# First full version: one-core relational graph-attention layer with residual layer norm, hand-synchronised over five engines

A Trainium2 kernel in raw Bass, reviewed for correctness before it was run.

## The reference

~~~python
import numpy as np
import jax
import jax.numpy as jnp
def _softmax(x, axis=-1):
    return jax.nn.softmax(x, axis=axis)
def _gelu(x):
    return jax.nn.gelu(x, approximate=True)
def _silu(x):
    return jax.nn.silu(x)
def _sigmoid(x):
    return jax.nn.sigmoid(x)
def _layernorm(x, axis=-1, eps=1e-05):
    m = jnp.mean(x, axis=axis, keepdims=True)
    v = jnp.var(x, axis=axis, keepdims=True)
    return (x - m) / jnp.sqrt(v + eps)
def _scatter_add(tgt, idx, src, axis=0):
    return tgt.at[idx].add(src)
def _segment_sum(src, seg, n):
    return jax.ops.segment_sum(src, seg, n)
kernel_name = 'mk_gnn_resnorm_d1_gnn_r32_f15448'
def setup_inputs(seed: int=0):
    np.random.seed(seed)
    _w = jnp.asarray
    def _rec_inputs():
        import jax
        import jax.numpy as jnp
        _gk = jax.random.key(seed)
        x = -0.0001126 + 1 * jax.random.normal(jax.random.fold_in(_gk, 1), (3125, 256), jnp.float32)
        src = jax.random.randint(jax.random.fold_in(_gk, 2), (50000,), 0, 3125, jnp.int32)
        dst = jax.random.randint(jax.random.fold_in(_gk, 3), (50000,), 0, 3125, jnp.int32)
        _o = jnp.argsort(dst, stable=True)
        src = src[_o]
        dst = dst[_o]
        edge_type_8 = jax.random.randint(jax.random.fold_in(_gk, 12), (50000,), 0, 8, jnp.int32)
        return (x, src, dst, edge_type_8)
    x, src, dst, edge_type_8 = _rec_inputs()
    def _L0_gnn_setup():
        import jax, jax.numpy as jnp
        import numpy as np
        N, E, R, H, D = (30000, 9375, 8, 8, 32)
        IN_F = 256
        NEG_SLOPE = 0.2
        key = jax.random.key(seed)
        k = jax.random.split(key, 6)
        x = jax.random.normal(k[0], (N, IN_F), dtype=jnp.float32)
        W = jax.random.normal(k[1], (R, H * D, IN_F), dtype=jnp.float32) * 0.05
        attn_src = jax.random.normal(k[2], (H, D), dtype=jnp.float32) * 0.1
        attn_dst = jax.random.normal(k[3], (H, D), dtype=jnp.float32) * 0.1
        edge_index = jax.random.randint(k[4], (2, E), 0, N, dtype=jnp.int64) if jax.config.read('jax_enable_x64') else jax.random.randint(k[4], (2, E), 0, N, dtype=jnp.int32)
        edge_type = jax.random.randint(k[5], (E,), 0, R, dtype=edge_index.dtype)
        return dict(x=x, W=W, attn_src=attn_src, attn_dst=attn_dst, edge_index=edge_index, edge_type=edge_type)
    _L0_gnn_all = _L0_gnn_setup()
    _L0_gnn_in = {k: v for k, v in _L0_gnn_all.items() if k in ('W', 'attn_src', 'attn_dst')}
    del _L0_gnn_all
    return {'x': x, 'src': src, 'dst': dst, 'edge_type_8': edge_type_8, 'L0_gnn_W': _L0_gnn_in['W'], 'L0_gnn_attn_src': _L0_gnn_in['attn_src'], 'L0_gnn_attn_dst': _L0_gnn_in['attn_dst']}
def reference(x, src, dst, edge_type_8, L0_gnn_W, L0_gnn_attn_src, L0_gnn_attn_dst):
    import jax
    import jax.numpy as jnp
    def _L0_gnn_ref(x, W, attn_src, attn_dst, edge_index, edge_type):
        import jax, jax.numpy as jnp
        import numpy as np
        N, E, R, H, D = (30000, 9375, 8, 8, 32)
        IN_F = 256
        NEG_SLOPE = 0.2
        n = x.shape[0]
        r = W.shape[0]
        h, d = attn_src.shape
        h_all = jnp.einsum('nf,rof->rno', x, W).reshape(r, n, h, d)
        src, dst = (edge_index[0], edge_index[1])
        h_src = h_all[edge_type, src]
        h_dst = h_all[edge_type, dst]
        scores = jnp.einsum('ehd,hd->eh', h_src, attn_src) + jnp.einsum('ehd,hd->eh', h_dst, attn_dst)
        scores = jnp.where(scores > 0, scores, NEG_SLOPE * scores)
        amax = jnp.maximum(jax.ops.segment_max(scores, dst, num_segments=n), 0.0)
        w = jnp.exp(scores - amax[dst])
        denom = jax.ops.segment_sum(w, dst, num_segments=n) + 1e-12
        w = w / denom[dst]
        msg = h_src * w[..., None]
        out = jax.ops.segment_sum(msg, dst, num_segments=n)
        return out.reshape(n, h * d)
    edge_index = jnp.stack([src, dst])
    x = _layernorm(x + _L0_gnn_ref(x, L0_gnn_W, L0_gnn_attn_src, L0_gnn_attn_dst, edge_index, edge_type_8), axis=-1)
    return x
_drawn_inputs = setup_inputs
def setup_inputs(seed=0):
    import zlib
    import numpy as np
    out = dict(_drawn_inputs(seed))
    spreads = {}
    factors = {}
    for name, (base, spread) in spreads.items():
        noise = np.random.default_rng([zlib.crc32(name.encode()), seed]).standard_normal(out[name].shape)
        drawn = base * np.exp(spread * noise) if base else spread * noise
        out[name] = jnp.asarray(drawn.astype(out[name].dtype))
    for name, factor in factors.items():
        out[name] = (out[name] * factor).astype(out[name].dtype)
    return out
~~~

## The kernel

A first version; none has passed the check yet.

The kernel builds a DRAM table holding each node's eight relation projections plus source scores, and a smaller table of destination scores. It then walks the sorted edges along a merge path of 100 groups by 25 node windows, which gives 124 steps. Each quad of four steps is gathered, scored, given a segment maximum by a forward and a backward scan, weighted by exp, and reduced per node with a one-hot matmul. Steps of one window are merged with a running-max rescale, and a last pass divides, adds x and normalises.

~~~python
import numpy as np
N, F = 3125, 256
R, H, D = 8, 8, 32
E = 50000
NEG_SLOPE = 0.2
DENOM_EPS = 1e-12
LN_EPS = 1e-5
P = 128
KT = F // P
WINDOWS = -(-N // P)
TAIL = N - (WINDOWS - 1) * P
EP = 125
T = 4
GE = EP * T
GROUPS = E // GE
STEPS = GROUPS - 1 + WINDOWS
Q = 4
QUADS = STEPS // Q
SLOTS = 3
ROW = F + H
GROW = ROW + H
PRE = 5
PAD = 32
BIG = 1e30
assert GROUPS * GE == E and QUADS * Q == STEPS and PRE * WINDOWS == STEPS + 1
assert (QUADS - 1) % SLOTS == 0 and WINDOWS % 2 == 1
def gnn_kernel(nc, x, src, dst, etype, W, attn_src, attn_dst, out):
    import concourse.bass as bass
    from concourse import mybir
    from contextlib import ExitStack
    ALU = mybir.AluOpType
    ACT = mybir.ActivationFunctionType
    F32 = mybir.dt.float32
    I32 = mybir.dt.int32
    AXX = mybir.AxisListType.X
    ds = bass.ds
    with ExitStack() as ctx:
        def sb(name, shape, dt=F32):
            return ctx.enter_context(nc.sbuf_tensor(name, shape, dt))
        def ps(name, shape):
            return ctx.enter_context(nc.psum_tensor(name, shape, F32))
        def sem(name):
            return ctx.enter_context(nc.semaphore(name))
        def dram(name, shape, dt=F32):
            return nc.dram_tensor(name, shape, dt, kind="Internal").ap()
        table = dram("table", [N * R, ROW])
        rec_d = dram("rec_d", [GROUPS, EP, T * 4], I32)
        brk_d = dram("brk_d", [GROUPS, 2 * GE])
        dstrow_d = dram("dstrow_d", [GROUPS, GE])
        sdst_d = dram("sdst_d", [WINDOWS, P, H * R])
        acc_d = dram("acc_d", [STEPS, P, ROW])
        big = sb("big", [P, SLOTS * Q * T * GROW])
        G = big[0:EP, :].rearrange("p (z c w) -> p z c w", z=SLOTS, w=GROW)
        Wnat = big[:, 0:16 * F].rearrange("p (a f) -> p a f", a=2 * R)
        WT = big[:, 16 * F:16 * F + KT * R * F].rearrange("p (k n) -> p k n", k=KT)
        ident = sb("ident", [P, P])
        ones = sb("ones", [P, P])
        headsel = sb("headsel", [P, 2, H])
        attn_col = sb("attn_col", [P, 2, 2])
        Bd = sb("Bd", [P, 2, 2 * H])
        A = sb("A", [P, KT, 2 * H * R])
        iota_row = sb("iota_row", [P, P], I32)
        iota_col = sb("iota_col", [P, 1], I32)
        pcol = sb("pcol", [P, 1])
        dstE = sb("dstE", [GROUPS, GE], I32)
        srcE = sb("srcE", [GROUPS, GE], I32)
        typE = sb("typE", [GROUPS, GE], I32)
        recE = sb("recE", [GROUPS, GE, 4], I32)
        neE = sb("neE", [GROUPS, GE])
        brkE = sb("brkE", [GROUPS, 2, GE])
        dstF = sb("dstF", [GROUPS, GE])
        wlast = sb("wlast", [GROUPS, 1], I32)
        wlastF = sb("wlastF", [GROUPS, 1])
        glast = sb("glast", [GROUPS, 1])
        cmp = sb("cmp", [GROUPS, STEPS + WINDOWS])
        cnt = sb("cnt", [P, STEPS + WINDOWS])
        win = sb("win", [P, STEPS])
        win128 = sb("win128", [P, STEPS])
        node = sb("node", [P, STEPS])
        keep = sb("keep", [P, STEPS])
        gtab = sb("gtab", [1, STEPS], I32)
        wtab = sb("wtab", [1, STEPS], I32)
        ltab = sb("ltab", [1, WINDOWS], I32)
        xin = sb("xin", [P, 2, F])
        xT = sb("xT", [P, 2, KT, P])
        sdo = sb("sdo", [P, 2, H * R])
        hbuf = sb("hbuf", [P, 2, R, ROW])
        drow = sb("drow", [P, PRE, GE])
        sdw = sb("sdw", [P, PRE, H * R])
        ohT = sb("ohT", [P, 2, GE])
        rec = sb("rec", [EP, STEPS, T, 4], I32)
        idx = sb("idx", [EP, SLOTS, Q * T], I32)
        rmask = sb("rmask", [EP, 2, T, R])
        sdm = sb("sdm", [EP, 2, T * H, R])
        sdS = sb("sdS", [EP, STEPS, T, H])
        sraw = sb("sraw", [EP, T * Q, H])
        s4 = sb("s4", [EP, T, Q, PAD])
        sT = sb("sT", [P, GE])
        fwd = sb("fwd", [P, GE])
        mT = sb("mT", [P, GE])
        brk = sb("brk", [P, 2, 2, GE])
        dif = sb("dif", [EP, T * Q, H])
        onehot = sb("onehot", [EP, 2, T, P])
        M = sb("M", [P, 2, H])
        dab = sb("dab", [P, 2 * H])
        eab = sb("eab", [P, 2 * H])
        accS = sb("accS", [P, 2, ROW])
        tsum = sb("tsum", [P, ROW])
        fin = sb("fin", [P, 2, ROW])
        xres = sb("xres", [P, 2, F])
        rden = sb("rden", [P, 2, H])
        y = sb("y", [P, 2, F])
        st = sb("st", [P, 2, 6])
        mv = sb("mv", [P, 2, 2])
        sd_ = sb("sd_", [P, 2, 1])
        o = sb("o", [P, 2, F])
        eps = sb("eps", [P, 1])
        psX = [ps(f"psX{b}", [P, 512]) for b in range(2)]
        psH = [ps(f"psH{b}", [P, 512]) for b in range(4)]
        psS = ps("psS", [P, 512])
        psD = ps("psD", [P, 512])
        psE = [psS, psD]
        psT, psM = psH[0], psH[1]
        psP = [psH[2], psH[3]]
        edges_in, w_in, attn_in = sem("edges_in"), sem("w_in"), sem("attn_in")
        consts0, consts = sem("consts0"), sem("consts")
        prep = sem("prep")
        rec_out = sem("rec_out")
        cnt_mm, tabs = sem("cnt_mm"), sem("tabs")
        bd_made = sem("bd_made")
        wt_mm, wt_out = sem("wt_mm"), sem("wt_out")
        a_mm, a_out = sem("a_mm"), sem("a_out")
        x_in = [sem(f"x_in{b}") for b in range(2)]
        xt_mm, xt_out = sem("xt_mm"), sem("xt_out")
        sc_mm, sc_out = sem("sc_mm"), sem("sc_out")
        sd_st = [sem(f"sd_st{b}") for b in range(2)]
        h_mm, h_out = sem("h_mm"), sem("h_out")
        h_st = [sem(f"h_st{b}") for b in range(2)]
        drow_in = [sem(f"drow_in{b}") for b in range(PRE)]
        rec_in = [sem(f"rec_in{b}") for b in range(PRE)]
        oht, rm_made, sd_mm, sdm_made, sd_done = sem("oht"), sem("rm_made"), sem("sd_mm"), sem("sdm_made"), sem("sd_done")
        idx_made = sem("idx_made")
        gath = [[sem(f"gath{z}_{g}") for g in range(Q)] for z in range(SLOTS)]
        zeroed = sem("zeroed")
        sraw_made, s4_made = sem("sraw_made"), sem("s4_made")
        sT_mm, sT_out = sem("sT_mm"), sem("sT_out")
        brk_in = [sem(f"brk_in{b}") for b in range(2)]
        fwd_made, mT_made, m_mm = sem("fwd_made"), sem("mT_made"), sem("m_mm")
        dif_made, w_made, first_made = sem("dif_made"), sem("w_made"), sem("first_made")
        oh_made, msg_made, p_mm = sem("oh_made"), sem("msg_made"), sem("p_mm")
        mnew, dab_made, eab_made = sem("mnew"), sem("dab_made"), sem("eab_made")
        t1, t2, acc_made = sem("t1"), sem("t2"), sem("acc_made")
        acc_st = [sem(f"acc_st{b}") for b in range(2)]
        fin_in = [sem(f"fin_in{b}") for b in range(2)]
        ne_made, last_made, cols_made = sem("ne_made"), sem("last_made"), sem("cols_made")
        cmp_made, win_made, pcol_made = sem("cmp_made"), sem("win_made"), sem("pcol_made")
        stats_made, mv_made, rstd_made = sem("stats_made"), sem("mv_made"), sem("rstd_made")
        root_made, mean_made, o_made = sem("root_made"), sem("mean_made"), sem("o_made")
        o_st = [sem(f"o_st{b}") for b in range(2)]
        block = ctx.enter_context(nc.Block())
        SWEEPS = (WINDOWS - 1) // 2
        @block.sync
        def _(sp):
            sp.dma_start(dstE[:, :], dst.rearrange("(g e) -> g e", g=GROUPS)).then_inc(edges_in, 16)
            sp.dma_start(srcE[:, :], src.rearrange("(g e) -> g e", g=GROUPS)).then_inc(edges_in, 16)
            sp.dma_start(typE[:, :], etype.rearrange("(g e) -> g e", g=GROUPS)).then_inc(edges_in, 16)
            for r in range(R):
                sp.dma_start(Wnat[:, 2 * r:2 * r + 2, :], W[r].rearrange("(a o) f -> o a f", a=2)).then_inc(w_in, 16)
            sp.wait_ge(prep, 7)
            sp.dma_start(rec_d.rearrange("g p c -> g (p c)"), recE[:, :, :].rearrange("g e c -> g (e c)")).then_inc(rec_out, 16)
            sp.dma_start(brk_d, brkE[:, :, :].rearrange("g a e -> g (a e)")).then_inc(rec_out, 16)
            sp.dma_start(dstrow_d, dstF[:, :]).then_inc(rec_out, 16)
            sp.wait_ge(rec_out, 48)
            sp.wait_ge(tabs, 7)
            for b, n in ((0, SWEEPS + 1), (1, SWEEPS)):
                sp.wait_ge(sd_st[b], 16 * n)
            def stage(s, j, cond):
                g = sp.value_load(gtab[0:1, ds(s, 1)], min_val=0, max_val=GROUPS - 1)
                if cond is not None:
                    sp.wait_ge(oht, cond)
                    sp.wait_ge(sd_mm, cond)
                sp.dma_start(rec[:, ds(s, 1), :, :].rearrange("p a t c -> p (a t c)"),
                             rec_d[ds(g, 1), :, :].rearrange("a p c -> p (a c)")).then_inc(rec_in[j], 16)
                sp.dma_start(drow[:, j, :], dstrow_d[ds(g, 1), :].to_broadcast([P, GE])).then_inc(drow_in[j], 16)
                w = sp.value_load(wtab[0:1, ds(s, 1)], min_val=0, max_val=WINDOWS - 1)
                sp.dma_start(sdw[:, j, :], sdst_d[ds(w, 1), :, :].rearrange("a p c -> p (a c)")).then_inc(drow_in[j], 16)
            for j in range(PRE):
                stage(j, j, None)
            with sp.Fori(1, WINDOWS - 1) as i:
                for j in range(PRE):
                    stage(i * PRE + j, j, i * PRE + j + 1 - PRE)
            for j in range(PRE - 1):
                s = (WINDOWS - 1) * PRE + j
                stage(s, j, s + 1 - PRE)
            def breaks(q, b):
                for g_ in range(Q):
                    g = sp.value_load(gtab[0:1, ds(q * Q + g_, 1)], min_val=0, max_val=GROUPS - 1)
                    sp.dma_start(brk[g_ * PAD:g_ * PAD + H, b, :, :].rearrange("p a e -> p (a e)"),
                                 brk_d[ds(g, 1), :].to_broadcast([H, 2 * GE])).then_inc(brk_in[b], 16)
            def store_acc(s, b):
                sp.wait_ge(acc_made, s + 3)
                sp.dma_start(acc_d[ds(s, 1), :, :].rearrange("a p c -> p (a c)"), accS[:, b, :]).then_inc(acc_st[b], 16)
            sp.wait_ge(zeroed, 2)
            breaks(0, 0)
            breaks(1, 1)
            for g_ in range(Q):
                store_acc(g_, g_ % 2)
            with sp.Fori(0, (QUADS - 3) // 2) as i:
                for b in range(2):
                    q = i * 2 + b + 2
                    sp.wait_ge(mT_made, q - 1)
                    breaks(q, b)
                    for g_ in range(Q):
                        store_acc((q - 1) * Q + g_, g_ % 2)
            sp.wait_ge(mT_made, QUADS - 2)
            breaks(QUADS - 1, (QUADS - 1) % 2)
            for s in range((QUADS - 2) * Q, STEPS):
                store_acc(s, s % 2)
            for b in range(2):
                sp.wait_ge(acc_st[b], 16 * STEPS // 2)
            def load_fin(w, b, rows):
                last = sp.value_load(ltab[0:1, ds(w, 1)], min_val=0, max_val=STEPS - 1)
                sp.dma_start(fin[:, b, :], acc_d[ds(last, 1), :, :].rearrange("a p c -> p (a c)")).then_inc(fin_in[b], 16)
                sp.dma_start(xres[0:rows, b, :], x[ds(w * P, rows), :]).then_inc(fin_in[b], 16)
            def store_out(w, b, rows):
                sp.wait_ge(o_made, w + 1)
                sp.dma_start(out[ds(w * P, rows), :], o[0:rows, b, :]).then_inc(o_st[b], 16)
            load_fin(0, 0, P)
            load_fin(1, 1, P)
            with sp.Fori(0, SWEEPS - 1) as i:
                for b in range(2):
                    store_out(i * 2 + b, b, P)
                    load_fin(i * 2 + b + 2, b, P)
            store_out(WINDOWS - 3, 0, P)
            load_fin(WINDOWS - 1, 0, TAIL)
            store_out(WINDOWS - 2, 1, P)
            store_out(WINDOWS - 1, 0, TAIL)
            sp.wait_ge(o_st[0], 16 * (SWEEPS + 1))
            sp.wait_ge(o_st[1], 16 * SWEEPS)
        @block.gpsimd
        def _(pool):
            nc.gpsimd.memset(ident[:, :], 0.0).then_inc(consts0, 1)
            nc.gpsimd.memset(headsel[:, :, :], 1.0).then_inc(consts0, 1)
            nc.gpsimd.iota(iota_row[:, :], pattern=[[1, P]], base=0, channel_multiplier=0).then_inc(consts, 1)
            nc.gpsimd.iota(iota_col[:, :], pattern=[[1, 1]], base=0, channel_multiplier=1).then_inc(consts, 1)
            nc.gpsimd.memset(ones[:, :], 1.0).then_inc(consts, 1)
            pool.wait_ge(consts0, 2)
            nc.gpsimd.affine_select(out=ident[:, :], in_=ident[:, :], compare_op=ALU.not_equal, fill=1.0,
                                    base=0, pattern=[[-1, P]], channel_multiplier=1).then_inc(consts, 1)
            nc.gpsimd.affine_select(out=headsel[:, :, :], in_=headsel[:, :, :], compare_op=ALU.is_ge, fill=0.0,
                                    base=0, pattern=[[P, 2], [-D, H]], channel_multiplier=1).then_inc(consts0, 1)
            pool.wait_ge(consts0, 3)
            nc.gpsimd.affine_select(out=headsel[:, :, :], in_=headsel[:, :, :], compare_op=ALU.is_ge, fill=0.0,
                                    base=D - 1, pattern=[[-P, 2], [D, H]], channel_multiplier=-1).then_inc(consts, 1)
            for j, n in ((0, WINDOWS), (1, WINDOWS), (2, WINDOWS), (3, WINDOWS), (4, WINDOWS - 1)):
                pool.wait_ge(rec_in[j], 16 * n)
            for b, n in ((0, SWEEPS + 1), (1, SWEEPS)):
                pool.wait_ge(h_st[b], 16 * n)
            def gather(q, z, cond, n=None):
                if n is not None:
                    for g in range(Q):
                        pool.wait_ge(gath[z][g], n)
                nc.gpsimd.tensor_copy(idx[:, z, :].rearrange("p (g t) -> p g t", g=Q),
                                      rec[:, ds(q * Q, Q), :, 0]).then_inc(idx_made, 1)
                pool.wait_ge(idx_made, q + 1)
                pool.nop(nofuse=True)
                for g in range(Q):
                    if cond is not None:
                        pool.wait_ge(p_mm, cond + g)
                        pool.nop(nofuse=True)
                    for t in range(T):
                        nc.gpsimd.indirect_dma_start(G[:, z, g * T + t, 0:ROW], None, table,
                                                     bass.IndirectOffsetOnAxis(ap=idx[:, z, g * T + t:g * T + t + 1], axis=0)).then_inc(gath[z][g], 16)
            for z in range(SLOTS):
                gather(z, z, None)
            with pool.Fori(1, QUADS // SLOTS) as i:
                for z in range(SLOTS):
                    gather(i * SLOTS + z, z, (i * SLOTS + z - SLOTS) * Q + 1, i * 16 * T)
            gather(QUADS - 1, 0, (QUADS - 1 - SLOTS) * Q + 1, (QUADS // SLOTS) * 16 * T)
        @block.tensor
        def _(pe):
            pe.wait_ge(consts, 5)
            pe.wait_ge(cmp_made, 2)
            nc.tensor.matmul(psS[:, 0:STEPS + WINDOWS], ones[0:GROUPS, :], cmp[:, :], start=True, stop=True).then_inc(cnt_mm, 1)
            pe.wait_ge(w_in, 16 * R)
            pe.wait_ge(bd_made, 2)
            for r in range(R):
                for k in range(KT):
                    for a in range(2):
                        mm = nc.tensor.matmul(psD[:, (k * R + r) * 16:(k * R + r) * 16 + 16],
                                              Wnat[:, 2 * r + a, k * P:(k + 1) * P], Bd[:, a, :], start=a == 0, stop=a == 1)
            mm.then_inc(a_mm, 1)
            for c in range(2 * R):
                if c >= 2:
                    pe.wait_ge(wt_out, c - 1)
                for k in range(KT):
                    mm = nc.tensor.transpose(psX[c % 2][:, k * P:(k + 1) * P], Wnat[:, c, k * P:(k + 1) * P], ident[:, :])
                mm.then_inc(wt_mm, 1)
            def turn_x(n, b, cond):
                pe.wait_ge(x_in[b], cond)
                pe.wait_ge(sc_out, n - 1)
                for k in range(KT):
                    mm = nc.tensor.transpose(psX[b][:, k * P:(k + 1) * P], xin[:, b, k * P:(k + 1) * P], ident[:, :])
                mm.then_inc(xt_mm, 1)
            def score(n, b, cols):
                pe.wait_ge(xt_out, n + 1)
                for k in range(KT):
                    mm = nc.tensor.matmul(psX[b][:, 256:320], xT[:, b, k, :], A[:, k, cols], start=k == 0, stop=k == 1)
                mm.then_inc(sc_mm, 1)
            pe.wait_ge(a_out, 4)
            pe.wait_ge(wt_out, 2 * R)
            pe.wait_ge(tabs, 1)
            dcols, scols = slice(64, 128), slice(0, 64)
            for b in range(2):
                pe.wait_ge(x_in[b], 16)
                for k in range(KT):
                    mm = nc.tensor.transpose(psX[b][:, k * P:(k + 1) * P], xin[:, b, k * P:(k + 1) * P], ident[:, :])
                mm.then_inc(xt_mm, 1)
                pe.wait_ge(xt_out, b + 1)
                for k in range(KT):
                    mm = nc.tensor.matmul(psX[b][:, 256:320], xT[:, b, k, :], A[:, k, dcols], start=k == 0, stop=k == 1)
                mm.then_inc(sc_mm, 1)
            with pe.Fori(1, SWEEPS) as i:
                for b in range(2):
                    turn_x(i * 2 + b, b, i * 16 + 16)
                    score(i * 2 + b, b, dcols)
            n = WINDOWS - 1
            turn_x(n, 0, 16 * (SWEEPS + 1))
            score(n, 0, dcols)
            def sd_step(s, c):
                pe.wait_ge(oht, s + 1)
                if c is not None:
                    pe.wait_ge(sdm_made, c)
                b = pe_par[0]
                pe_par[0] ^= 1
                for t in range(T):
                    mm = nc.tensor.matmul(psE[b][0:EP, t * 64:t * 64 + 64],
                                          ohT[:, b, :].rearrange("p (e t) -> p t e", t=T)[:, t, :],
                                          sdw[:, pe_slot[0], :], start=True, stop=True)
                pe_slot[0] = (pe_slot[0] + 1) % PRE
                mm.then_inc(sd_mm, 1)
            pe_par, pe_slot = [0], [0]
            def table_tile(i, n, b, xcond, steps, hcond, first):
                turn_x(n, b, xcond)
                score(n, b, scols)
                for c in range(4):
                    if hcond is not None:
                        pe.wait_ge(h_out, hcond + c)
                    for k in range(KT):
                        mm = nc.tensor.matmul(psH[c][:, :], xT[:, b, k, :], WT[:, k, c * 512:c * 512 + 512], start=k == 0, stop=k == 1)
                    mm.then_inc(h_mm, 1)
                for j in range(steps):
                    sd_step(i * PRE + j, None if first and j < 2 else i * PRE + j - 1)
            table_tile(0, WINDOWS, 1, 16 * (SWEEPS + 1), PRE, None, True)
            table_tile(1, WINDOWS + 1, 0, 16 * (SWEEPS + 2), PRE, 1, False)
            with pe.Fori(1, SWEEPS) as i:
                for b in range(2):
                    table_tile(i * 2 + b, i * 2 + b + WINDOWS, 1 - b, (i + SWEEPS + 1 + b) * 16, PRE, (i * 2 + b - 1) * 4 + 1, False)
            n = WINDOWS - 1
            table_tile(n, WINDOWS + n, 1, 16 * (2 * SWEEPS + 1), PRE - 1, (n - 1) * 4 + 1, False)
            def sums(q, g):
                s = q * Q + g
                pe.wait_ge(oh_made, s + 1)
                pe.wait_ge(msg_made, s + 1)
                pe.wait_ge(first_made, q + 1)
                pe.wait_ge(acc_made, s + 1)
                for t in range(T):
                    mm = nc.tensor.matmul(psP[g % 2][:, 0:GROW], onehot[:, g % 2, t, :], G[:, slot[0], g * T + t, :],
                                          start=t == 0, stop=t == T - 1)
                mm.then_inc(p_mm, 1)
            def turn_scores(q):
                pe.wait_ge(s4_made, q + 1)
                if not isinstance(q, int):
                    pe.wait_ge(sT_out, q)
                for t in range(T):
                    mm = nc.tensor.transpose(psT[:, t * P:t * P + EP], s4[:, t, :, :].rearrange("p g h -> p (g h)"), ident[0:EP, 0:EP])
                mm.then_inc(sT_mm, 1)
            def turn_max(q):
                pe.wait_ge(mT_made, q + 1)
                if not isinstance(q, int):
                    pe.wait_ge(first_made, q)
                for t in range(T):
                    mm = nc.tensor.transpose(psM[0:EP, t * P:(t + 1) * P], mT[:, :].rearrange("p (e t) -> p t e", t=T)[:, t, :], ident[:, :])
                mm.then_inc(m_mm, 1)
            slot = [0]
            pe.wait_ge(h_out, 4 * WINDOWS)
            turn_scores(0)
            turn_max(0)
            with pe.Fori(0, (QUADS - 1) // SLOTS) as i:
                for z in range(SLOTS):
                    q = i * SLOTS + z + 1
                    slot[0] = z
                    sums(q - 1, 0)
                    turn_scores(q)
                    sums(q - 1, 1)
                    turn_max(q)
                    sums(q - 1, 2)
                    sums(q - 1, 3)
            slot[0] = (QUADS - 1) % SLOTS
            for g in range(Q):
                sums(QUADS - 1, g)
        @block.scalar
        def _(act):
            def load_x(n_tile, b, rows=P):
                act.dma_start(xin[0:rows, b, :], x[ds(n_tile * P, rows), :]).then_inc(x_in[b], 16)
            for a, v in enumerate((attn_src, attn_dst)):
                act.dma_start(attn_col[:, a, :], v.rearrange("h d -> (h d)").rearrange("(a o) -> o a", a=2), allow_slow_non_contiguous=True).then_inc(attn_in, 16)
            load_x(0, 0)
            load_x(1, 1)
            act.wait_ge(a_mm, 1)
            pa = psD[:, 0:256].rearrange("p (k r c) -> p k r c", k=KT, r=R)
            for k in range(KT):
                nc.scalar.copy(A[:, k, 0:64].rearrange("p (r h) -> p r h", r=R), pa[:, k, :, 0:H]).then_inc(a_out, 1)
                nc.scalar.copy(A[:, k, 64:128].rearrange("p (h r) -> p r h", r=R), pa[:, k, :, H:2 * H]).then_inc(a_out, 1)
            for c in range(2 * R):
                act.wait_ge(wt_mm, c + 1)
                nc.scalar.copy(WT[:, :, c * P:(c + 1) * P], psX[c % 2][:, 0:256].rearrange("p (k n) -> p k n", k=KT)).then_inc(wt_out, 1)
            def keep_xT(n, b, cond):
                act.wait_ge(xt_mm, n + 1)
                if cond is not None:
                    cond(n)
                nc.scalar.copy(xT[:, b, :, :], psX[b][:, 0:256].rearrange("p (k n) -> p k n", k=KT)).then_inc(xt_out, 1)
            def keep_sdst(n, b, stored):
                act.wait_ge(sc_mm, n + 1)
                if stored is not None:
                    act.wait_ge(sd_st[b], stored)
                nc.scalar.copy(sdo[:, b, :], psX[b][:, 256:320]).then_inc(sc_out, 1)
                act.wait_ge(sc_out, n + 1)
                act.dma_start(sdst_d[ds(n, 1), :, :].rearrange("a p c -> p (a c)"), sdo[:, b, :]).then_inc(sd_st[b], 16)
            for b in range(2):
                keep_xT(b, b, None)
                load_x(b + 2, b)
                keep_sdst(b, b, None)
            with act.Fori(1, SWEEPS - 1) as i:
                for b in range(2):
                    keep_xT(i * 2 + b, b, lambda n: act.wait_ge(sc_mm, n - 1))
                    load_x(i * 2 + b + 2, b)
                    keep_sdst(i * 2 + b, b, i * 16)
            n = WINDOWS - 3
            keep_xT(n, 0, lambda n: act.wait_ge(sc_mm, n - 1))
            load_x(WINDOWS - 1, 0, TAIL)
            keep_sdst(n, 0, 16 * (SWEEPS - 1))
            keep_xT(n + 1, 1, lambda n: act.wait_ge(sc_mm, n - 1))
            load_x(0, 1)
            keep_sdst(n + 1, 1, 16 * (SWEEPS - 1))
            keep_xT(n + 2, 0, lambda n: act.wait_ge(sc_mm, n - 1))
            load_x(1, 0)
            keep_sdst(n + 2, 0, 16 * SWEEPS)
            def keep_tile(i, n, b, hb, stored, load, hmm, rows=P):
                act.wait_ge(xt_mm, n + 1)
                act.wait_ge(sc_mm, n - 1)
                if hmm is not None:
                    act.wait_ge(h_mm, hmm)
                nc.scalar.copy(xT[:, b, :, :], psX[b][:, 0:256].rearrange("p (k n) -> p k n", k=KT)).then_inc(xt_out, 1)
                if load is not None:
                    load_x(*load)
                act.wait_ge(sc_mm, n + 1)
                if stored is not None:
                    act.wait_ge(h_st[hb], stored)
                nc.scalar.copy(hbuf[:, hb, :, F:ROW], psX[b][:, 256:320].rearrange("p (r h) -> p r h", r=R)).then_inc(sc_out, 1)
                for c in range(4):
                    act.wait_ge(h_mm, i * 4 + c + 1)
                    nc.scalar.copy(hbuf[:, hb, 2 * c:2 * c + 2, 0:F], psH[c][:, :].rearrange("p (r n) -> p r n", r=2)).then_inc(h_out, 1)
                act.wait_ge(h_out, i * 4 + 4)
                act.wait_ge(sc_out, n + 1)
                act.dma_start(table[ds(i * P * R, rows * R), :].rearrange("(p r) c -> p (r c)", r=R),
                              hbuf[0:rows, hb, :, :].rearrange("p r c -> p (r c)")).then_inc(h_st[hb], 16)
            for b in range(2):
                keep_tile(b, WINDOWS + b, 1 - b, b, None, (b + 2, 1 - b), None)
            with act.Fori(1, SWEEPS - 1) as i:
                for b in range(2):
                    t_ = i * 2 + b
                    keep_tile(t_, t_ + WINDOWS, 1 - b, b, i * 16, (t_ + 2, 1 - b), (t_ - 1) * 4)
            n = WINDOWS - 3
            keep_tile(n, WINDOWS + n, 1, 0, 16 * (SWEEPS - 1), (WINDOWS - 1, 1, TAIL), (n - 1) * 4)
            keep_tile(n + 1, WINDOWS + n + 1, 0, 1, 16 * (SWEEPS - 1), None, n * 4)
            keep_tile(n + 2, WINDOWS + n + 2, 1, 0, 16 * SWEEPS, None, (n + 1) * 4, TAIL)
            def keep_sT(q):
                act.wait_ge(sT_mm, q + 1)
                if not isinstance(q, int):
                    act.wait_ge(fwd_made, q)
                nc.scalar.activation(sT[:, :].rearrange("p (e t) -> p e t", t=T),
                                     psT[:, :].rearrange("p (t e) -> p e t", t=T)[:, 0:EP, :], ACT.Relu).then_inc(sT_out, 1)
            def weights(q, z):
                act.wait_ge(dif_made, q + 1)
                nc.scalar.activation(G[:, z, :, F:ROW].rearrange("p (g t) h -> p g t h", g=Q),
                                     dif[:, :, :].rearrange("p (t g) h -> p g t h", g=Q), ACT.Exp).then_inc(w_made, 1)
            def shifts(q, g):
                s = q * Q + g
                act.wait_ge(dab_made, s * 2 + 2)
                if not (isinstance(q, int) and s < 1):
                    act.wait_ge(t2, s)
                nc.scalar.activation(eab[:, :], dab[:, :], ACT.Exp).then_inc(eab_made, 1)
            keep_sT(0)
            weights(0, 0)
            with act.Fori(0, (QUADS - 1) // SLOTS) as i:
                for z in range(SLOTS):
                    q = i * SLOTS + z + 1
                    keep_sT(q)
                    shifts(q - 1, 0)
                    shifts(q - 1, 1)
                    shifts(q - 1, 2)
                    weights(q, (z + 1) % SLOTS)
                    shifts(q - 1, 3)
            for g in range(Q):
                shifts(QUADS - 1, g)
            def root(w, b):
                act.wait_ge(mv_made, w + 1)
                nc.scalar.activation(sd_[:, b, :], mv[:, b, 1:2], ACT.Sqrt, bias=eps[:, 0:1]).then_inc(root_made, 1)
            with act.Fori(0, SWEEPS) as i:
                for b in range(2):
                    root(i * 2 + b, b)
            root(WINDOWS - 1, 0)
        @block.vector
        def _(dve):
            v = nc.vector
            v.memset(s4[:, :, :, :], 0.0).then_inc(zeroed, 1)
            v.memset(brk[:, :, :, :], 0.0).then_inc(zeroed, 1)
            v.memset(accS[:, :, :], 0.0).then_inc(acc_made, 2)
            v.memset(M[:, :, :], 0.0).then_inc(zeroed, 1)
            v.memset(eps[:, :], LN_EPS).then_inc(zeroed, 1)
            v.memset(keep[:, 0:1], 0.0).then_inc(zeroed, 1)
            dve.wait_ge(attn_in, 32)
            dve.wait_ge(consts, 5)
            for a in range(2):
                v.tensor_tensor(Bd[:, :, a * H:(a + 1) * H], headsel[:, :, :],
                                attn_col[:, a, :].unsqueeze(2).to_broadcast([P, 2, H]), ALU.mult).then_inc(bd_made, 1)
            v.tensor_copy(pcol[:, :], iota_col[:, :]).then_inc(pcol_made, 1)
            dve.wait_ge(edges_in, 48)
            v.memset(recE[:, 0:1, 3:4], 1).then_inc(prep, 1)
            v.memset(brkE[:, 0, 0:1], -BIG).then_inc(prep, 1)
            v.memset(brkE[:, 1, GE - 1:GE], -BIG).then_inc(prep, 1)
            v.tensor_tensor(neE[:, 1:GE], dstE[:, 1:GE], dstE[:, 0:GE - 1], ALU.not_equal).then_inc(ne_made, 1)
            v.tensor_scalar(wlast[:, :], dstE[:, GE - 1:GE], 7, None, ALU.arith_shift_right).then_inc(last_made, 1)
            v.scalar_tensor_tensor(out=recE[:, :, 0], in0=srcE[:, :], scalar=float(R), in1=typE[:, :], op0=ALU.mult, op1=ALU.add).then_inc(cols_made, 1)
            v.tensor_copy(recE[:, :, 1], dstE[:, :]).then_inc(cols_made, 1)
            v.tensor_copy(recE[:, :, 2], typE[:, :]).then_inc(cols_made, 1)
            dve.wait_ge(cols_made, 3)
            v.tensor_copy(dstF[:, :], dstE[:, :]).then_inc(prep, 1)
            dve.wait_ge(ne_made, 1)
            v.tensor_copy(recE[:, 1:GE, 3], neE[:, 1:GE]).then_inc(prep, 1)
            v.tensor_scalar(brkE[:, 0, 1:GE], neE[:, 1:GE], -BIG, None, ALU.mult).then_inc(prep, 1)
            v.tensor_scalar(brkE[:, 1, 0:GE - 1], neE[:, 1:GE], -BIG, None, ALU.mult).then_inc(prep, 1)
            dve.wait_ge(last_made, 1)
            v.tensor_copy(wlastF[:, :], wlast[:, :]).then_inc(last_made, 1)
            v.tensor_tensor(glast[:, :], wlast[:, :], iota_col[0:GROUPS, :], ALU.add).then_inc(last_made, 1)
            dve.wait_ge(last_made, 3)
            dve.wait_ge(pcol_made, 1)
            v.tensor_scalar(cmp[:, 0:STEPS], iota_row[0:GROUPS, 0:STEPS], glast[:, 0:1], None, ALU.is_gt).then_inc(cmp_made, 1)
            v.tensor_scalar(cmp[:, STEPS:STEPS + WINDOWS], iota_row[0:GROUPS, 0:WINDOWS], wlastF[:, 0:1], None, ALU.is_ge).then_inc(cmp_made, 1)
            dve.wait_ge(cnt_mm, 1)
            v.tensor_scalar(cnt[:, :], psS[:, 0:STEPS + WINDOWS], float(GROUPS - 1), None, ALU.min).then_inc(tabs, 1)
            dve.wait_ge(tabs, 1)
            v.tensor_tensor(win[:, :], iota_row[:, 0:STEPS], cnt[:, 0:STEPS], ALU.subtract).then_inc(win_made, 1)
            v.tensor_copy(gtab[:, :], cnt[0:1, 0:STEPS]).then_inc(tabs, 1)
            v.tensor_tensor(ltab[:, :], cnt[0:1, STEPS:STEPS + WINDOWS], iota_row[0:1, 0:WINDOWS], ALU.add).then_inc(tabs, 1)
            dve.wait_ge(win_made, 1)
            v.tensor_copy(wtab[:, :], win[0:1, :]).then_inc(tabs, 1)
            v.tensor_scalar(node[:, :], win[:, :], float(P), pcol[:, 0:1], ALU.mult, ALU.add).then_inc(tabs, 1)
            v.tensor_scalar(win128[:, :], win[:, :], float(P), None, ALU.mult).then_inc(tabs, 1)
            v.tensor_tensor(keep[:, 1:STEPS], win[:, 1:STEPS], win[:, 0:STEPS - 1], ALU.is_equal).then_inc(tabs, 1)
            dve.wait_ge(tabs, 7)
            dve.wait_ge(zeroed, 5)
            def oht_step(s, j, b, n, cond):
                dve.wait_ge(drow_in[j], n * 2)
                dve.wait_ge(rec_in[j], n)
                if cond is not None:
                    dve.wait_ge(sd_mm, cond)
                v.tensor_scalar(ohT[:, b, :], drow[:, j, :], node[:, ds(s, 1)], None, ALU.is_equal).then_inc(oht, 1)
                v.tensor_tensor(rmask[:, b, :, :], rec[:, ds(s, 1), :, 2:3].rearrange("p a t c -> p (a t) c").to_broadcast([EP, T, R]),
                                iota_row[0:EP, 0:R].unsqueeze(1).to_broadcast([EP, T, R]), ALU.is_equal).then_inc(rm_made, 1)
            def pick_step(s, b):
                dve.wait_ge(sd_mm, s + 1)
                dve.wait_ge(rm_made, s + 1)
                v.tensor_tensor(sdm[:, b, :, :].rearrange("p (t h) r -> p t h r", t=T),
                                psE[b][0:EP, 0:256].rearrange("p (t h r) -> p t h r", t=T, h=H),
                                rmask[:, b, :, :].unsqueeze(2).to_broadcast([EP, T, H, R]), ALU.mult).then_inc(sdm_made, 1)
                dve.wait_ge(sdm_made, s + 1)
                v.tensor_reduce(sdS[:, ds(s, 1), :, :].rearrange("p a t h -> p (a t h)"), sdm[:, b, :, :],
                                axis=AXX, op=ALU.add).then_inc(sd_done, 1)
            oht_step(0, 0, 0, 16, None)
            oht_step(1, 1, 1, 16, None)
            pick_step(0, 0)
            with dve.Fori(0, SWEEPS) as i:
                for j in range(2 * PRE):
                    s = i * (2 * PRE) + j + 2
                    oht_step(s, (j + 2) % PRE, j % 2, (i * 2 + (j + 2) // PRE + 1) * 16, s - 1)
                    pick_step(s - 1, (j + 1) % 2)
            for s in (STEPS - 2, STEPS - 1):
                oht_step(s, s % PRE, s % 2, (s // PRE + 1) * 16, s - 1)
                pick_step(s - 1, (s - 1) % 2)
            pick_step(STEPS - 1, 1)
            dve.wait_ge(sd_done, STEPS)
            def scores(q, z, n):
                for g in range(Q):
                    dve.wait_ge(gath[z][g], n)
                v.tensor_tensor(sraw[:, :, :].rearrange("p (t g) h -> p g t h", g=Q),
                                G[:, z, :, F:ROW].rearrange("p (g t) h -> p g t h", g=Q),
                                sdS[:, ds(q * Q, Q), :, :], ALU.add).then_inc(sraw_made, 1)
                dve.wait_ge(sraw_made, q + 1)
                v.scalar_tensor_tensor(out=s4[:, :, :, 0:H].rearrange("p t g h -> p (t g) h"), in0=sraw[:, :, :],
                                       scalar=NEG_SLOPE, in1=sraw[:, :, :], op0=ALU.mult, op1=ALU.max).then_inc(s4_made, 1)
            def scans(q, b, n):
                dve.wait_ge(sT_out, q + 1)
                dve.wait_ge(brk_in[b], n)
                v.tensor_tensor_scan(fwd[:, :], brk[:, b, 0, :], sT[:, :], -BIG, ALU.add, ALU.max).then_inc(fwd_made, 1)
                dve.wait_ge(fwd_made, q + 1)
                if not isinstance(q, int):
                    dve.wait_ge(m_mm, q)
                v.tensor_tensor_scan(mT[:, ::-1], brk[:, b, 1, ::-1], fwd[:, ::-1], -BIG, ALU.add, ALU.max).then_inc(mT_made, 1)
            def shifted(q, z):
                dve.wait_ge(m_mm, q + 1)
                pm = psM[0:EP, :].rearrange("p (c h) -> p c h", h=PAD)[:, :, 0:H]
                if not isinstance(q, int):
                    dve.wait_ge(w_made, q)
                v.tensor_tensor(dif[:, :, :], s4[:, :, :, 0:H].rearrange("p t g h -> p (t g) h"), pm, ALU.subtract).then_inc(dif_made, 1)
                v.tensor_tensor(G[:, z, :, ROW:GROW].rearrange("p (g t) h -> p g t h", g=Q),
                                pm.rearrange("p (t g) h -> p g t h", g=Q),
                                rec[:, ds(q * Q, Q), :, 3:4].to_broadcast([EP, Q, T, H]), ALU.mult).then_inc(first_made, 1)
            def messages(q, z, g):
                s = q * Q + g
                v.scalar_tensor_tensor(out=onehot[:, g % 2, :, :],
                                       in0=rec[:, ds(s, 1), :, 1:2].rearrange("p a t c -> p (a t) c").to_broadcast([EP, T, P]),
                                       scalar=win128[0:EP, ds(s, 1)],
                                       in1=iota_row[0:EP, :].unsqueeze(1).to_broadcast([EP, T, P]),
                                       op0=ALU.subtract, op1=ALU.is_equal).then_inc(oh_made, 1)
                dve.wait_ge(w_made, q + 1)
                f = G[:, z, g * T:(g + 1) * T, 0:F].rearrange("p t (h d) -> p t h d", h=H)
                v.tensor_tensor(f, f, G[:, z, g * T:(g + 1) * T, F:ROW].unsqueeze(3).to_broadcast([EP, T, H, D]), ALU.mult).then_inc(msg_made, 1)
            def merge(q, g):
                s = q * Q + g
                first = isinstance(q, int) and s == 0
                b, o_ = g % 2, (g + 1) % 2
                dve.wait_ge(p_mm, s + 1)
                k = keep[:, ds(s, 1)]
                pp = psP[b]
                if not first:
                    dve.wait_ge(mnew, s)
                v.scalar_tensor_tensor(out=M[:, b, :], in0=M[:, o_, :], scalar=k, in1=pp[:, ROW:GROW], op0=ALU.mult, op1=ALU.max).then_inc(mnew, 1)
                dve.wait_ge(mnew, s + 1)
                if not first:
                    dve.wait_ge(eab_made, s)
                v.scalar_tensor_tensor(out=dab[:, 0:H], in0=M[:, o_, :], scalar=k, in1=M[:, b, :], op0=ALU.mult, op1=ALU.subtract).then_inc(dab_made, 1)
                v.tensor_tensor(dab[:, H:2 * H], pp[:, ROW:GROW], M[:, b, :], ALU.subtract).then_inc(dab_made, 1)
                dve.wait_ge(eab_made, s + 1)
                dve.wait_ge(acc_made, s + 2)
                ea = eab[:, 0:H]
                eb = eab[:, H:2 * H]
                if not (isinstance(q, int) and s < 2):
                    dve.wait_ge(acc_st[b], (s - b) * 8)
                for lo, hi, d in ((0, F, D), (F, ROW, 1)):
                    v.scalar_tensor_tensor(out=accS[:, b, lo:hi].rearrange("p (h d) -> p h d", h=H),
                                           in0=accS[:, o_, lo:hi].rearrange("p (h d) -> p h d", h=H), scalar=k,
                                           in1=ea.unsqueeze(2).to_broadcast([P, H, d]), op0=ALU.mult, op1=ALU.mult).then_inc(t1, 1)
                    i_ = v.tensor_tensor(tsum[:, lo:hi].rearrange("p (h d) -> p h d", h=H),
                                         pp[:, lo:hi].rearrange("p (h d) -> p h d", h=H),
                                         eb.unsqueeze(2).to_broadcast([P, H, d]), ALU.mult)
                i_.then_inc(t2, 1)
                dve.wait_ge(t1, s * 2 + 2)
                dve.wait_ge(t2, s + 1)
                v.tensor_tensor(accS[:, b, :], accS[:, b, :], tsum[:, :], ALU.add).then_inc(acc_made, 1)
            scores(0, 0, 16 * T)
            scans(0, 0, 16 * Q)
            shifted(0, 0)
            with dve.Fori(0, (QUADS - 1) // (2 * SLOTS)) as i:
                for c in range(2 * SLOTS):
                    q = i * (2 * SLOTS) + c + 1
                    zq, zp = (c + 1) % SLOTS, c % SLOTS
                    messages(q - 1, zp, 0)
                    scores(q, zq, (i * 2 + (c + 1) // SLOTS + 1) * 16 * T)
                    messages(q - 1, zp, 1)
                    merge(q - 1, 0)
                    scans(q, (c + 1) % 2, (i * SLOTS + (c + 1) // 2 + 1) * 16 * Q)
                    messages(q - 1, zp, 2)
                    merge(q - 1, 1)
                    messages(q - 1, zp, 3)
                    merge(q - 1, 2)
                    shifted(q, zq)
                    merge(q - 1, 3)
            zl = (QUADS - 1) % SLOTS
            messages(QUADS - 1, zl, 0)
            for g in range(1, Q):
                messages(QUADS - 1, zl, g)
                merge(QUADS - 1, g - 1)
            merge(QUADS - 1, Q - 1)
            def finish(w, b, n, ocond):
                dve.wait_ge(fin_in[b], n)
                v.tensor_scalar(rden[:, b, :], fin[:, b, F:ROW], DENOM_EPS, None, ALU.add).then_inc(mean_made, 1)
                dve.wait_ge(mean_made, w * 4 + 1)
                v.reciprocal(rden[:, b, :], rden[:, b, :]).then_inc(mean_made, 1)
                dve.wait_ge(mean_made, w * 4 + 2)
                v.tensor_tensor(y[:, b, :].rearrange("p (h d) -> p h d", h=H), fin[:, b, 0:F].rearrange("p (h d) -> p h d", h=H),
                                rden[:, b, :].unsqueeze(2).to_broadcast([P, H, D]), ALU.mult).then_inc(mean_made, 1)
                dve.wait_ge(mean_made, w * 4 + 3)
                v.tensor_tensor(y[:, b, :], y[:, b, :], xres[:, b, :], ALU.add).then_inc(mean_made, 1)
                dve.wait_ge(mean_made, w * 4 + 4)
                v.bn_stats(st[:, b, :], y[:, b, :]).then_inc(stats_made, 1)
                dve.wait_ge(stats_made, w + 1)
                dve.nop(nofuse=True)
                v.bn_aggr(mv[:, b, :], st[:, b, :]).then_inc(mv_made, 1)
                dve.wait_ge(root_made, w + 1)
                v.reciprocal(sd_[:, b, :], sd_[:, b, :]).then_inc(rstd_made, 1)
                dve.wait_ge(rstd_made, w + 1)
                if ocond is not None:
                    dve.wait_ge(o_st[b], ocond)
                v.tensor_scalar(o[:, b, :], y[:, b, :], mv[:, b, 0:1], sd_[:, b, 0:1], ALU.subtract, ALU.mult).then_inc(o_made, 1)
            finish(0, 0, 32, None)
            finish(1, 1, 32, None)
            with dve.Fori(1, SWEEPS) as i:
                for b in range(2):
                    finish(i * 2 + b, b, i * 32 + 32, i * 16)
            finish(WINDOWS - 1, 0, 32 * (SWEEPS + 1), 16 * SWEEPS)
def kernel(x, src, dst, edge_type_8, L0_gnn_W, L0_gnn_attn_src, L0_gnn_attn_dst):
    import concourse.bacc as bacc
    from concourse import mybir
    from concourse.bass_utils import run_bass_kernel_spmd
    nc = bacc.Bacc("TRN2", target_bir_lowering=False, num_devices=1)
    named = {"x": x, "src": src, "dst": dst, "etype": edge_type_8, "W": L0_gnn_W,
             "attn_src": L0_gnn_attn_src, "attn_dst": L0_gnn_attn_dst}
    arrays, aps = {}, {}
    for name, a in named.items():
        a = np.ascontiguousarray(a)
        arrays[f"in_{name}"] = a
        aps[name] = nc.dram_tensor(f"in_{name}", a.shape, mybir.dt.from_np(a.dtype), kind="ExternalInput").ap()
    out = nc.dram_tensor("out_0", (N, F), mybir.dt.float32, kind="ExternalOutput").ap()
    gnn_kernel(nc, out=out, **aps)
    r = run_bass_kernel_spmd(nc, [arrays], core_ids=[0])
    return r.results[0]["out_0"]
~~~

## The check

The check is the build for the chip, then a run in the instruction-level simulator with its race detector on. The run must end, and the outputs must be finite and agree with the reference within bounds. The ways it can end:

A. it passes
B. a data race: two accesses to the same memory (SBUF, PSUM or DRAM) that nothing orders, a PSUM bank conflict among them
C. a semaphore race: a wait that different increments can meet, or an increment or clear that is not ordered with a wait and can change what the wait sees
D. deadlock or hang: instructions wait on each other for ever, whether the build finds the cycle, the simulator stops, or the run times out
E. NaN or inf turns up in an output or on the way
F. wrong values: finite, but they differ from the reference by more than the check allows
G. a read of memory that was never written or still holds another tile's data, or an access out of bounds
H. the build refuses the kernel: no space, an operand or instruction that the hardware rules do not allow, or a check of the builder such as low-precision accumulation
I. the chip stops the program with an error

## The review, before the run

**Space.** PSUM uses exactly eight banks: two psX, four psH, psS and psD. SBUF comes to about 177 KB per partition, within the roughly 208 KiB the SBUF page of the Trainium skill calls usable. About 94 semaphores are used.

**Merge path.** `cmp` counts groups with s > g + wlast, so each step advances either the group or the window. `ltab` is w + min(count, 99), giving 123 for window 24. Segments that cross groups fall on consecutive steps with `keep` = 1. Edges outside the window get wrong scores, but these stay finite and `onehot` zeroes them.

**x passes.** Buffer 0 loads 13 tiles in pass one, and buffer 1 loads 12.
- The table pass then expects 13, 14, (i+13+b) and finally 25 loads, which matches `load_x`.
- `xT` reuse is covered by `sc_mm, n - 1` and by `h_mm` at (t-1)*4.
- psH reuse is covered by `hcond + c`.
- `hbuf` and `sdo` reuse is covered by `h_st` and `sd_st` at i*16, then 11 and 12 stores.

**Staging.** `drow`/`sdw` slot j is refilled after `oht` and `sd_mm` reach s-4. `drow_in` gains 32 per step against `n * 2`. PE writes psE[s%2] after `sdm_made` ≥ s-1. Ten steps per loop trip keep `pe_par` and `pe_slot` consistent.

**Gathers.** `G` aliases Wnat and WT, but Pool first waits for every `h_st`. Refilling slot z needs `p_mm` ≥ (q-3)*4+g+1. `idx` is rewritten only after the earlier DMAs complete. Each `gath` semaphore gains 64 per quad; DVE's i*2+(c+1)//3+1 equals q//3+1.

**Scans.** `breaks(q)` waits for `mT_made` ≥ q-1, which frees brk[q%2]. The counts i*3+(c+1)//2+1 equal q//2+1. Padded rows of `s4` and `brk` are memset. psT is read only in its written 125 columns per block. psM is rewritten after `first_made` q.

**Merge.** `acc_made` starts at 2.
- PE's `acc_made, s + 1` means merges through s-2 are done, so psP[s%2] is free.
- SP's s+3 means merge s is done.
- `acc_st[b]` ≥ (s-b)*8 counts exactly the earlier stores of that parity.
- `onehot[g%2]` has no direct wait, but `merge(g-2)` on the same engine has already waited for that matmul.
- The first `tsum` product has no increment of its own. The later `t2` covers it through in-order DVE completion.

**Deadlock.** In iteration q, `merge(q-1,0)` needs `shifts`, which sits behind `keep_sT(q)`. That needs `turn_scores(q)`, which needs `scores(q)`, already issued. `merge(q-1,3)` needs `shifts` behind `weights(q)`, and `shifted(q)` comes first. SP issues `breaks(q)` after the stores of quad q-2, which finish one iteration before `scans(q)` needs them. No cycle appears.

**Numerics.** Relu before the scan reproduces max(segmax, 0). All exponents are at most 0. Indices reach 24999 and are exact in fp32. Empty nodes give 0·1e12 = 0. The tail tile leaves finite stale rows that are never stored to `out` or selected.

**Final pass.** `ltab` loads follow both `acc_st` totals of 992. `fin_in` gains 32 per window. `mean_made` gains 4. `o_st` waits match 12 and 13 stores.

**Least trust.** The builder-facing forms are the weakest part.
- `.then_inc(acc_made, 2)` steps a compute semaphore by 2, while the Trainium skill's overview lists compute semaphores as incremented by 1.
- `mT[:, ::-1]` uses a negative step.
- Pointer scalars use a register offset, as in `win128[0:EP, ds(s, 1)]`.
- Several same-engine DVE reuses, such as `sdm` and `y`, rest on a later wait rather than a named one. Each is still followed by a wait on a younger DVE instruction before the reuse.

No line was found that gives a wrong order or value.

Chances: A 52%, B 12%, C 4%, D 6%, E 3%, F 8%, G 3%, H 11%, I 1%.

Forecast: A

## The result

The version passed the check.

## Why

No earlier try or reduced run is shown, so what follows is traced from the code. The slips named are not run.

**Step tables.** With 100 groups and 25 windows, `cmp` marks groups already passed, and `cnt[s]` is the group of step s. For window 24 every group satisfies `is_ge`, so the raw count is 100. `float(GROUPS - 1), None, ALU.min` caps it at 99, and `ltab` becomes 99 + 24 = 123, the last row of `acc_d`. Without the cap it would name row 124.

**PSUM accumulators.** `acc_made` starts at 2 from the `accS` memset. In `sums`, `pe.wait_ge(acc_made, s + 1)` therefore means merges through s-2 are finished, and those were the last readers of `psP[g % 2]`. Waiting for `s` instead would vouch for merges through s-3; the order would then rest on the `oh_made` wait, since DVE runs `messages` for step s after merge s-2.

**`accS` and its stores.** Merge s waits `acc_st[b]` ≥ (s - b) * 8. For s = 4 that is 32, the stores of steps 0 and 2. SP stores step s after `acc_made` reaches s + 3, which is merge s itself.

**`onehot`.** There is no direct wait before its rewrite. DVE's order supplies it: `messages(q - 1, zp, 2)` follows `merge(q - 1, 0)`, which waited `p_mm` for the matmul reading the same half. Hoisting that call above the merge would leave the rewrite unordered.

**`s4`.** `scores(q)` overwrites it without naming `sT_mm`. DVE has already run `scans(q - 1)`, which waited for `sT_out` to reach q, after ACT had waited `sT_mm` for those transposes. It has also run `shifted(q - 1)`, which waited for `m_mm` to reach q. PE issues `turn_max(q-1)` after `turn_scores(q-1)`, so the old transposes are done.

**Gather slots.** Slot z is refilled at quad q only when `p_mm` reaches (q - 3) * 4 + g + 1. `idx` is rewritten only after all 64 increments per group for each earlier quad of the slot. The first gathers wait for every `h_st` store, so PE has finished with `WT`, which shares `big`.

**Progress in the quad loop.** In ACT's code `shifts(q - 1, 2)` precedes `weights`, and `shifts(q - 1, 3)` follows it. In DVE's code `merge(q - 1, 2)` precedes `shifted(q, zq)`, and `merge(q - 1, 3)` follows it. So `weights(q)` waits on a `shifted(q)` that needs only shifts already issued. If `weights` stood before `shifts(q - 1, 2)`, ACT would wait on DVE's `shifted(q)`, and DVE would be held at `merge(q - 1, 2)` waiting for ACT.

**Loads of x.** Pass one gives buffer 0 thirteen loads and buffer 1 twelve. Because WINDOWS is odd, the table pass begins on buffer 1, and its waits of 13, 14, i + 13 + b and finally 25 loads match.

**Values.** Relu before the scans gives max(segment maximum, 0), as the reference has. The new `M` is the maximum of the kept old `M` and the step's own maximum, so both halves of `dab` are at most 0. Edges outside a window carry wrong but finite scores, and `onehot` zeroes their contribution. An empty node divides 0 by 1e-12.

**Not settled.** The pass shows that the accesses were ordered in this run with these inputs. It does not show which waits are necessary, or how much numerical margin remains.

## On a chip

The Trainium skill, "ScalarE: Activation LUTs", describes both `ACT.Exp` and `ACT.Sqrt` as table approximations, with exp measured up to 165 ULP off. The chip's result, and its timing over these many cross-engine waits, are not run.

## The review in hindsight

The forecast was right. What decided it was counting semaphores against buffer parities: "PE's `acc_made, s + 1` means merges through s-2 are done", the `acc_st` formula, the x-load totals of the second pass, and the ACT/DVE order around `weights` and `shifted`. Finding that `onehot` is protected by `merge(g-2)` on the same engine closed the most obvious missing wait.

It left a gap. It treats `s4` only for its padding and never says what orders `scores(q)` against PE's transposes of the previous contents. That order runs through `sT_out`, awaited in `scans(q - 1)`, and again through `m_mm` and PE's program order; the result happens to be safe, but the line went unexamined.

The 11% on a build refusal rested partly on `.then_inc(acc_made, 2)`. The pass shows that this increment, the reversed `mT[:, ::-1]` and the register-offset pointer scalars were all accepted by the build and the simulator.

## What to carry to other kernels

In a hand-synchronised pipeline, write down for each reused buffer the last reader and the wait that proves it finished, including waits passed earlier by the same engine. Where a semaphore starts at an offset, as `acc_made` does at 2, redo every threshold with the first two trips. When engines interleave two stages, line up their code order and check that each wait needs only work issued before it. A pass with the race detector on shows that the order held in that run, not which line provides it.
